# A change to a kernel

A Trainium2 kernel in raw Bass. Each change is traced through the code before it is run; then its result is given, and at the end why.

## The inputs

From the reference program:

~~~python
kernel_name = 'mk_xattn_ffn_d2_seqx_r8_62f09e'
~~~

The reference program's inputs, by name, type and shape:

~~~text
x: float32 [16, 128, 256]
ctx_2048: float32 [16, 128, 256]
L0_xattn_w: float32 [256]
L0_xattn_u: float32 [256]
L0_ffn_gate_w: float32 [16, 256]
L0_ffn_w13: float32 [16, 352, 256]
L0_ffn_w2: float32 [16, 256, 176]
L0_ffn_sw13: float32 [704, 256]
L0_ffn_sw2: float32 [256, 352]
L1_ffn_weight: float32 [256, 256]
L1_ffn_scale: float32 [256]
~~~

## The kernel

This version passes the check below. Parts that the changes do not touch are left out, as marked.

~~~python
from contextlib import ExitStack
import concourse.bass as bass
from concourse import mybir
F32 = mybir.dt.float32
F32R = mybir.dt.float32r
F16 = mybir.dt.float16
ALU = mybir.AluOpType
ACT = mybir.ActivationFunctionType
AX_X = mybir.AxisListType.X
P = 128
BATCH, POS, FEAT = 16, 128, 256
HALF = FEAT // P
BB = 4
BLOCKS = BATCH // BB
# ... lines 15 to 19 left out
CH = POS // HEADS
PAIRS = HEADS // 2
STACK = 6 * CH
LN_EPS = 1e-5
BALL_EPS = 1e-7
MAX_NORM = 0.99
NEG = -1e38
CLAMP = 60.0
W_SCALE = 64.0
# ... lines 29 to 45 stand in the diff
    return [(n, slot - wkv_start(n)) for n in range(BLOCKS) if 0 <= slot - wkv_start(n) < SLOTS]
def route_parts():
    parts, landed, had = [], [], [0, 0, 0]
    for r in range(ROUTED * BLOCKS):
        j = r % ROUTED
        cuts = []
        row = j * P
        while row < (j + 1) * P:
            e = row // INNER
            end = min((e + 1) * INNER, (j + 1) * P)
            cuts.append((e, row - j * P, end - j * P))
            row = end
        had[r % 3] += len(cuts)
        parts.append(cuts)
        landed.append(16 * had[r % 3])
    return parts, landed
def bank_uses():
# ... lines 63 to 91 stand in the diff
    misc_no, score_no = bank_uses()
    score_of = {no: key for key, no in score_no.items()}
    parts, parts_in = route_parts()
    c_scratch = nc.dram_tensor("c_scratch", (2, EXPERTS, TOK), F32, kind="Internal").ap()
    q_scratch = nc.dram_tensor("q_scratch", (2, 2, P, FEAT), F32, kind="Internal").ap()
    m_scratch = nc.dram_tensor("m_scratch", (2, HEADS, FEAT), F32, kind="Internal").ap()
    with ExitStack() as ctx:
        def sb(name, shape, dt=F32):
            return ctx.enter_context(nc.sbuf_tensor(name, shape, dt))
        def bank(name):
            return ctx.enter_context(nc.psum_tensor(name, [P, 512], F32))
        w13_hi = sb("w13_hi", [P, TILES, 2, HALF, P], F16)
        w13_lo = sb("w13_lo", [P, TILES, 2, HALF, P], F16)
        w2_hi = sb("w2_hi", [P, TILES, FEAT], F16)
        w2_lo = sb("w2_lo", [P, TILES, FEAT], F16)
        gw = sb("gw", [P, HALF, EXPERTS])
        gw_hi = sb("gw_hi", [P, HALF, EXPERTS], F16)
        gw_lo = sb("gw_lo", [P, HALF, EXPERTS], F16)
        arena = sb("arena", [P, 9 * FEAT])
        stage = [arena[:, 3 * FEAT * i:3 * FEAT * (i + 1)] for i in range(3)]
        ysb = arena[:, 0:HALF * TOK].rearrange("p (h t) -> p h t", h=HALF)
        kraw = arena[0:STACK, 4 * FEAT:8 * FEAT].rearrange("p (a k) -> p a k", a=PAIRS)
        vb = arena[:, 8 * FEAT:9 * FEAT].rearrange("p (h t) -> p h t", h=HALF)
        eye_sb = sb("eye_sb", [P, P])
        wu = sb("wu", [P, HALF, 2])
        ffn_sb = sb("ffn_sb", [P, HALF, FEAT])
# ... lines 118 to 124 stand in the diff
        top = sb("top", [P, BB, POS + 1])
        num_s = sb("num_s", [P, BB, POS + 1])
        den_s = sb("den_s", [P, BB, POS + 1])
        keep = sb("keep", [P, BB, POS])
        take = sb("take", [P, BB, POS])
        now = sb("now", [P, BB, POS])
        take_v = sb("take_v", [P, BB, POS])
        now_v = sb("now_v", [P, BB, POS])
        yk = take_v
        stats = sb("stats", [P, BB, 6])
        mv = sb("mv", [P, BB, 2])
        ve = sb("ve", [P, BB])
        rstd = sb("rstd", [P, BB])
# ... lines 138 to 147 left out
        xT_hi = [sb(f"xT_hi{i}", [P, HALF, TOK], F16) for i in range(2)]
        xT_lo = [sb(f"xT_lo{i}", [P, HALF, TOK], F16) for i in range(2)]
# ... lines 150 to 152 left out
        h_hi = [sb(f"h_hi{i}", [P, TOK], F16) for i in range(2)]
        h_lo = [sb(f"h_lo{i}", [P, TOK], F16) for i in range(2)]
        stats3 = sb("stats3", [P, 6])
        mv3 = sb("mv3", [P, 2])
        ve3 = sb("ve3", [P, 1])
        rstd3 = sb("rstd3", [P, 1])
        q = sb("q", [P, FEAT])
        q_hi = sb("q_hi", [P, FEAT], F32R)
        q_lo = sb("q_lo", [P, FEAT], F32R)
        qz = [sb(f"qz{i}", [P, PAIRS, 2 * FEAT], F32R) for i in range(2)]
        ks = [sb(f"ks{i}", [P, PAIRS, FEAT], F32R) for i in range(2)]
        v_hi = sb("v_hi", [P, HALF, HEADS, CH + 1], F16)
        v_lo = sb("v_lo", [P, HALF, HEADS, CH + 1], F16)
# ... lines 166 to 173 stand in the diff
        mv4 = sb("mv4", [P, 2])
        ve4 = sb("ve4", [P, 1])
        rstd4 = sb("rstd4", [P, 1])
        x4n = sb("x4n", [P, FEAT])
        x4T = sb("x4T", [P, HALF, POS])
        fo = sb("fo", [P, FEAT])
        sc = sb("sc", [P, 12])
        gate_ps, up_ps = bank("gate_ps"), bank("up_ps")
        y_ps = [bank("y_ps0"), bank("y_ps1")]
# ... lines 183 to 192 left out
        x_in = sem("x_in")
# ... lines 194 to 200 left out
        exps_ready = sem("exps_ready")
        vs_ready = sem("vs_ready")
        yk_ready = sem("yk_ready")
# ... lines 204 to 219 left out
        pr_hi_ready = sem("pr_hi_ready")
# ... lines 221 to 248 left out
        av_done = sem("av_done")
# ... lines 250 to 252 left out
        misc_written = sem("misc_written")
# ... lines 254 to 259 left out
        stored = sem("stored")
# ... lines 261 to 264 left out
        N_CONSTS = 2
        N_SET = 12
        block = ctx.enter_context(nc.Block())
        @block.sync
        def _(sp):
            def load_const(dst, src):
                sp.dma_start(dst, src).then_inc(consts_in, 16)
            sp.dma_start(wu[:, :, :], decay_bonus).then_inc(early_in, 16)
# ... lines 273 to 283 stand in the diff
                for h in range(HALF):
                    sp.dma_start(vT[:, h, :, :], ctx_feat[BB * n:BB * n + BB, h * P:(h + 1) * P, :].rearrange("b p t -> p b t")).then_inc(v_in, 16)
                if n == 0:
                    load_const(ffn_sb[:, :, :], ffn_w)
                    load_const(ffn_s[:, :], ffn_scale.partition_broadcast(P))
# ... lines 289 to 295 stand in the diff
                    if n >= 2:
                        for i in range(3):
                            last = max(r for r in range(ROUTED * (n - 1)) if r % 3 == i)
                            sp.wait_ge(route_in[i], parts_in[last])
                    sp.dma_start(c_scratch[n % 2], cT[:, :]).then_inc(route_out, 16)
            def route(slot):
                t = (slot + 3) // 3
                n, j = t // TILES, t % TILES
                if slot % 3 == 0 and 0 <= t < TILES * BLOCKS and j < ROUTED:
# ... lines 305 to 321 left out
            def attention(m, a):
# ... lines 323 to 339 left out
                    sp.dma_start(q_scratch[i, 0], q_hi[:, :].bitcast(F32)).then_inc(q_out[i], 16)
                    sp.wait_ge(q_lo_ready, m + 1)
                    sp.dma_start(q_scratch[i, 1], q_lo[:, :].bitcast(F32)).then_inc(q_out[i], 16)
                if a == 4:
                    sp.wait_ge(q_out[i], 32 * (m // 2 + 1))
                    if m >= 2:
                        sp.wait_ge(score_written, score_no[("exp", m - 2, 7)])
                    for row, part, head, col in ((0, 0, 0, 0), (16, 1, 0, 0), (64, 0, 0, 0),
# ... lines 348 to 354 stand in the diff
                    sp.dma_start(m_scratch[i], shift[:, :].bitcast(F32)).then_inc(shift_out, 16)
                    sp.wait_ge(shift_out, 16 * (m + 1))
                    for half in range(2):
                        sp.dma_start(qz[i][STACK + half:STACK + half + 1, :, half * FEAT:(half + 1) * FEAT].bitcast(F32),
# ... lines 359 to 365 stand in the diff
                for m, a in attn_steps(slot):
                    attention(m, a)
                for n, w in wkv_steps(slot):
                    wkv(n, w)
            sp.wait_ge(stored, 16 * BATCH)
        @block.gpsimd
        def _(pool):
            nc.gpsimd.memset(neg_half[:, :], -0.5).then_inc(consts_set, 1)
# ... lines 374 to 383 left out
            def norm_scale(var_ready, no, dst, src, width, rstd_ready):
                pool.wait_ge(var_ready, no)
                nc.gpsimd.tensor_tensor(dst, src, neg_half[:, 0:width], ALU.pow).then_inc(rstd_ready, 1)
            def moe(slot):
                t, r = slot // 3, slot % 3
                if r == 2 and 0 <= t < TILES * BLOCKS:
# ... lines 390 to 397 left out
                    nc.gpsimd.tensor_tensor(w2_lo[:, j, :], stage[j % 3][:, 2 * FEAT:3 * FEAT], w2_hi[:, j, :],
                                            ALU.subtract).then_inc(w2_lo_ready, 1)
            def attention(m, a):
                i = m % 2
                if a == 0:
                    norm_scale(var3_ready, m + 1, rstd3[:, :], ve3[:, :], 1, rstd3_ready)
                if a == 1:
                    pool.wait_ge(q_hi_ready, m + 1)
# ... lines 406 to 443 stand in the diff
                            pool.wait_ge(v_in, 32 * (n + 1))
                        pool.wait_ge(exps_ready, 3 * c + 3)
                        nc.gpsimd.tensor_tensor(take_v[:, :, :], take[:, :, :], vT[:, h, :, :], ALU.mult).then_inc(vs_ready, 1)
                        nc.gpsimd.tensor_tensor(now_v[:, :, :], now[:, :, :], vT[:, h, :, :], ALU.mult).then_inc(vs_ready, 1)
            for slot in range(FIRST_SLOT, LAST_SLOT + 1):
                moe(slot)
                weights(slot)
                for m, a in attn_steps(slot):
                    attention(m, a)
                for n, w in wkv_steps(slot):
                    wkv(n, w)
        @block.scalar
        def _(act):
            def moe(slot):
                t, r = slot // 3, slot % 3
                if 0 <= t < TILES * BLOCKS:
# ... lines 460 to 464 left out
                    if r == 2:
# ... lines 466 to 468 left out
                        nc.scalar.activation(h_hi[t % 2][:, :], hb[t % 2][:, :], ACT.Copy).then_inc(h_hi_ready, 1)
                n = slot // SLOTS - 1
                if 0 <= n < BLOCKS and slot % SLOTS == 2:
# ... lines 472 to 474 left out
                    for c in range(HALF):
                        nc.scalar.activation(ysb[:, c, :], y_ps[c][:, :], ACT.Copy,
                                             scale=1.0 / (H_SCALE * W_SCALE)).then_inc(y_copied, 1)
            def weights(slot):
                if slot % 3 == 0 and 0 <= slot // 3 + 3 < TILES:
                    j = slot // 3 + 3
                    act.wait_ge(stage_in[j % 3], 16 * (j // 3 + 1))
                    nc.scalar.activation(w13_hi[:, j, :, :, :].rearrange("p a b c -> p (a b c)"),
                                         stage[j % 3][:, 0:2 * FEAT], ACT.Copy, scale=W_SCALE).then_inc(w13_hi_ready, 1)
                    act.wait_ge(w13_lo_ready, j + 1)
                    nc.scalar.activation(w2_hi[:, j, :], stage[j % 3][:, 2 * FEAT:3 * FEAT], ACT.Copy).then_inc(w2_hi_ready, 1)
            def attention(m, a):
                i = m % 2
                if a == 1:
                    act.wait_ge(q_ready, m + 1)
                    if m >= 1:
                        act.wait_ge(q_out[(m - 1) % 2], 32 * ((m - 1) // 2 + 1))
                    nc.scalar.activation(q_hi[:, :], q[:, :], ACT.Copy).then_inc(q_hi_ready, 1)
                if a == 2:
                    act.wait_ge(kraw_in, 16 * (m + 1))
# ... lines 495 to 538 stand in the diff
                        nc.scalar.activation(keep[:, :, :], keep[:, :, :], ACT.Exp, bias=wu[:, h, 0:1]).then_inc(exps_ready, 1)
# ... lines 540 to 554 stand in the diff
                    nc.scalar.activation(cT[:, :], misc_ps[0:EXPERTS, :], ACT.Copy).then_inc(misc_read, 1)
            act.wait_ge(early_in, 16 * N_EARLY)
            nc.scalar.activation(gw_hi[:, :, :], gw[:, :, :], ACT.Copy, scale=W_SCALE).then_inc(gate_w_hi, 1)
            for slot in range(FIRST_SLOT, LAST_SLOT + 1):
                moe(slot)
                weights(slot)
                for m, a in attn_steps(slot):
                    attention(m, a)
# ... lines 563 to 565 left out
        def _(dve):
# ... lines 567 to 571 left out
            def norm_stats(xs, st, mean_var, var_eps, var_ready):
                for b, xb in enumerate(xs):
                    ins = nc.vector.bn_stats(st[b], xb)
                link(ins)
                for b in range(len(xs)):
                    ins = nc.vector.bn_aggr(mean_var[b], st[b])
                link(ins)
                nc.vector.tensor_scalar(var_eps[0], var_eps[1], LN_EPS, None, ALU.add).then_inc(var_ready, 1)
            def moe(slot):
                t, r = slot // 3, slot % 3
                if 0 <= t < TILES * BLOCKS:
# ... lines 583 to 595 left out
                        if t >= 2:
                            dve.wait_ge(h_lo_ready, t - 1)
                        if j < ROUTED:
                            nc.vector.tensor_tensor(hb[t % 2][:, :], t1[:, :], up_ps[:, :], ALU.mult).then_inc(h_ready, 1)
                        else:
                            nc.vector.scalar_tensor_tensor(hb[t % 2][:, :], t1[:, :], ROUTE_SCALE, up_ps[:, :], ALU.mult,
                                                           ALU.mult).then_inc(h_ready, 1)
                n = slot // SLOTS - 1
# ... lines 604 to 610 stand in the diff
            def weights(slot):
                if slot % 3 == 0 and 0 <= slot // 3 + 3 < TILES:
                    j = slot // 3 + 3
                    dve.wait_ge(stage_in[j % 3], 16 * (j // 3 + 1))
                    part = stage[j % 3][:, 2 * FEAT:3 * FEAT]
                    nc.vector.tensor_scalar(part, part, W_SCALE, None, ALU.mult)
                    dve.wait_ge(w13_hi_ready, j + 1)
                    nc.vector.scalar_tensor_tensor(w13_lo[:, j, :, :, :].rearrange("p a b c -> p (a b c)"),
                                                   stage[j % 3][:, 0:2 * FEAT], W_SCALE,
# ... lines 620 to 626 stand in the diff
                    dve.wait_ge(rstd3_ready, m + 1)
                    if m >= 1:
                        dve.wait_ge(q_lo_ready, m)
                    nc.vector.tensor_scalar(q[:, :], xb, mv3[:, 0:1], rstd3[:, 0:1], ALU.subtract, ALU.mult).then_inc(q_ready, 1)
                if a == 3:
# ... lines 632 to 662 stand in the diff
                    nc.vector.tensor_tensor(fo[:, :], misc_ps[:, 0:FEAT], ffn_s[:, :], ALU.mult).then_inc(misc_read, 1)
# ... lines 664 to 676 stand in the diff
                    link(nc.vector.tensor_scalar(sc[:, 8:9], sc[:, 7:8], BALL_EPS, None, ALU.max))
                    link(nc.vector.reciprocal(sc[:, 9:10], sc[:, 8:9]))
                    link(nc.vector.tensor_scalar(sc[:, 10:11], sc[:, 9:10], MAX_NORM, 1.0, ALU.mult, ALU.min))
# ... lines 680 to 692 stand in the diff
                if w == 0:
                    dve.wait_ge(x_in, 16 * (n + 1))
                    block_norm(n, 0)
                if w == 1:
                    if n >= 1:
                        dve.wait_ge(misc_written, misc_no[("x2", n - 1, 1)])
# ... lines 699 to 706 stand in the diff
                        dve.wait_ge(misc_read, misc_no[("k", n, h)])
                        for b in range(BB):
                            ins = nc.vector.tensor_tensor_scan(top[:, b, 1:POS + 1], wu[:, h, 0:1].to_broadcast([P, POS]),
# ... lines 710 to 775 stand in the diff
                    link(nc.vector.tensor_reduce(small[:, 2, :], route[:, :, :], AX_X, ALU.add))
                    link(nc.vector.tensor_scalar(small[:, 2, :], small[:, 2, :], 1e-20, None, ALU.add))
                    link(nc.vector.reciprocal(small[:, 3, :], small[:, 2, :]))
                    link(nc.vector.tensor_scalar(small[:, 3, :], small[:, 3, :], ROUTE_SCALE, None, ALU.mult))
                    nc.vector.tensor_tensor(route[:, :, :], route[:, :, :],
                                            small[:, 3, :].unsqueeze(2).to_broadcast([P, BB, EXPERTS]), ALU.mult).then_inc(route_set, 1)
            for i in range(2):
                nc.vector.memset(ks[i][STACK:P, :, :].bitcast(F32), 1.0).then_inc(consts_set, 1)
# ... lines 784 to 786 left out
            for slot in range(FIRST_SLOT, LAST_SLOT + 1):
# ... lines 788 to 794 left out
        def _(pe):
            def misc_free(key):
                if misc_no[key] > 1:
                    pe.wait_ge(misc_read, misc_no[key] - 1)
# ... lines 799 to 810 left out
            def down(t):
# ... lines 812 to 817 left out
                for c in range(HALF):
                    cols = slice(c * P, (c + 1) * P)
                    nc.tensor.matmul(y_ps[c][:, :], w2_hi[:, j, cols], h_hi[t % 2][:, :], start=(j == 0), stop=False)
                    nc.tensor.matmul(y_ps[c][:, :], w2_lo[:, j, cols], h_hi[t % 2][:, :], start=False, stop=False)
                    ins = nc.tensor.matmul(y_ps[c][:, :], w2_hi[:, j, cols], h_lo[t % 2][:, :], start=False,
                                           stop=(j == TILES - 1))
                ins.then_inc(y_done, 1)
            def moe(slot):
                t, r = slot // 3, slot % 3
                n, j = t // TILES, t % TILES
                if 0 <= t < TILES * BLOCKS:
                    if r == 0:
                        if j == 0:
                            pe.wait_ge(misc_read, misc_no[("x2", n, 1)])
# ... lines 832 to 840 left out
                if r == 2 and 0 <= t - 1 < TILES * BLOCKS:
                    down(t - 1)
                b = slot // SLOTS - 1
                if 0 <= b < BLOCKS and slot % SLOTS == 4:
                    pe.wait_ge(y_copied, 2 * (b + 1))
                    for bb in range(BB):
                        for c in range(HALF):
                            col = (bb % 2) * FEAT + c * P
                            ins = nc.tensor.transpose(y_ps[bb // 2][:, col:col + P], ysb[:, c, bb * P:(bb + 1) * P], eye_sb[:, :])
# ... lines 850 to 857 stand in the diff
                        pe.wait_ge(ks_ready, m + 1)
                    score_free(("max", m, v))
                    for half in range(2):
                        col = half * FEAT + tt * P
# ... lines 862 to 883 stand in the diff
                        if m >= 1:
                            pe.wait_ge(att_ready, m)
                    pe.wait_ge(pr_lo_ready, 8 * m + e + 1)
                    for half in range(2):
                        h = p + PAIRS * half
                        for tt in range(HALF):
                            cols = slice(half * FEAT + tt * P, half * FEAT + (tt + 1) * P)
# ... lines 891 to 912 stand in the diff
                        ins = nc.tensor.matmul(misc_ps[:, 0:FEAT], x4T[:, h, :], ffn_sb[:, h, :], start=(h == 0), stop=(h == HALF - 1))
# ... lines 914 to 938 stand in the diff
                    for b in range(BB):
                        for k in range(HALF):
                            tok = slice(b * P, (b + 1) * P)
                            for xt, wt in ((xT_hi, gw_hi), (xT_lo, gw_hi), (xT_hi, gw_lo)):
                                ins = nc.tensor.matmul(misc_ps[:, b * EXPERTS:(b + 1) * EXPERTS], xt[i][:, k, tok], wt[:, k, :],
# ... lines 944 to 950 stand in the diff
                        ins = nc.tensor.transpose(misc_ps[0:EXPERTS, b * P:(b + 1) * P], route[:, b, :], eye_sb[:, :])
                    ins.then_inc(misc_written, 1)
            pe.wait_ge(early_in, 16 * N_EARLY)
            pe.wait_ge(consts_in, 16 * N_CONSTS)
            pe.wait_ge(consts_set, N_SET)
            for slot in range(FIRST_SLOT, LAST_SLOT + 1):
                moe(slot)
                for m, a in attn_steps(slot):
# ... lines 959 to 999 left out
~~~

## The check

Each version is built for the chip and then run in the instruction-level simulator with its race detector on. The run must end, and the outputs must be finite and agree with the reference within bounds. A version can fail by a data race, a semaphore race, a deadlock, NaN or inf, wrong values, a read of memory that it has not written, or a refusal by the build. The simulator fills memory that was never written with NaN and refuses most reads of bytes that still belong to an earlier tile.

## Change 1, to the kernel above

~~~diff
--- before.py
+++ after.py
@@ -29,17 +29,21 @@
 H_SCALE = 8.0
 ROUTE_SCALE = H_SCALE * 0.5 / (W_SCALE * W_SCALE)
 SLOTS = 3 * TILES
-WKV_START = 23 - SLOTS
-WKV_HALF = 13
-ATTN_GAP = 18
+WKV_START = 6 - SLOTS
+K_TURN, HALVES, HALF_GAP, Y_TURN = 3, 6, 16, 18
+X2_NORM, X2_TURN, GATE, TOP, ROUTE = 42, 46, 51, 53, 60
+ATTN_GAP, ATTN_LAST_GAP = 18, 18
+MAXIMA, SHIFT, EXPS, VALUES, VALUES_OUT, ATT_TURN, X4_TURN, FFN = 8, 17, 22, 25, 34, 35, 39, 41
+V_SPLIT = 16
 FIRST_SLOT = WKV_START
-ATTN_LAST = 38
+ATTN_LAST = FFN + 6
 ROUTED = EXPERTS * INNER // P
-LAST_SLOT = SLOTS * BLOCKS + 5 + ATTN_GAP * (BB - 1) + ATTN_LAST
+LAST_SLOT = SLOTS * BLOCKS + 5 + ATTN_LAST_GAP * (BB - 1) + ATTN_LAST
 def wkv_start(n):
     return WKV_START + SLOTS * n
 def attn_start(m):
-    return SLOTS * (m // BB + 1) + 5 + ATTN_GAP * (m % BB)
+    gap = ATTN_LAST_GAP if m // BB == BLOCKS - 1 else ATTN_GAP
+    return SLOTS * (m // BB + 1) + 5 + gap * (m % BB)
 def attn_steps(slot):
     return [(m, slot - attn_start(m)) for m in range(BATCH) if 0 <= slot - attn_start(m) <= ATTN_LAST]
 def wkv_steps(slot):
@@ -63,29 +67,29 @@
     misc, score = {}, {}
     for slot in range(FIRST_SLOT, LAST_SLOT + 1):
         for m, a in attn_steps(slot):
-            if 6 <= a < 14:
-                score[("max", m, a - 6)] = len(score) + 1
-            if a == 14:
+            if MAXIMA <= a < MAXIMA + 8:
+                score[("max", m, a - MAXIMA)] = len(score) + 1
+            if a == SHIFT:
                 misc[("shift", m)] = len(misc) + 1
-            if 18 <= a < 26:
-                score[("exp", m, a - 18)] = len(score) + 1
-            if a == 29:
+            if EXPS <= a < EXPS + 8:
+                score[("exp", m, a - EXPS)] = len(score) + 1
+            if a == ATT_TURN:
                 misc[("att", m)] = len(misc) + 1
-            if a == 32:
+            if a == X4_TURN:
                 misc[("x4", m)] = len(misc) + 1
-            if a == 33:
+            if a == FFN:
                 misc[("ffn", m)] = len(misc) + 1
         for n, w in wkv_steps(slot):
             for h in range(HALF):
-                if w == 3 + h:
+                if w == K_TURN + h:
                     misc[("k", n, h)] = len(misc) + 1
-                if w == 16 + WKV_HALF * h:
+                if w == HALVES + Y_TURN + HALF_GAP * h:
                     misc[("y", n, h)] = len(misc) + 1
-                if w == 33 + 2 * h:
+                if w == X2_TURN + 2 * h:
                     misc[("x2", n, h)] = len(misc) + 1
-            if w == 38:
+            if w == GATE:
                 misc[("gate", n)] = len(misc) + 1
-            if w == 46:
+            if w == ROUTE:
                 misc[("route", n)] = len(misc) + 1
     return misc, score
 def build(nc, x, ctx_feat, ctx_heads, experts, gate_w, decay_bonus, ffn_w, ffn_scale, eye, out):
@@ -118,7 +122,7 @@
         ffn_s = sb("ffn_s", [P, FEAT])
         neg_half = sb("neg_half", [P, BB])
         pos_half = sb("pos_half", [P, 1])
-        res = [sb(f"res{i}", [P, BB, FEAT]) for i in range(3)]
+        res = [sb(f"res{i}", [P, BB, FEAT]) for i in range(BLOCKS)]
         xn = sb("xn", [P, BB, FEAT])
         vT = sb("vT", [P, HALF, BB, POS])
         kT = [sb(f"kT{h}", [P, BB, POS]) for h in range(HALF)]
@@ -166,8 +170,8 @@
         mx = sb("mx", [P, HALF, HEADS])
         shift = sb("shift", [HEADS, FEAT], F32R)
         pr = [sb(f"pr{i}", [P, 2 * FEAT]) for i in range(2)]
-        pr_hi = [sb(f"pr_hi{i}", [P, 2 * FEAT], F16) for i in range(2)]
-        pr_lo = [sb(f"pr_lo{i}", [P, 2 * FEAT], F16) for i in range(2)]
+        pr_hi = [sb(f"pr_hi{i}", [P, 2 * FEAT], F16) for i in range(4)]
+        pr_lo = [sb(f"pr_lo{i}", [P, 2 * FEAT], F16) for i in range(4)]
         rsum = sb("rsum", [P, HALF * HEADS])
         att = sb("att", [P, HALF, POS])
         stats4 = sb("stats4", [P, 6])
@@ -273,11 +277,7 @@
             sp.dma_start(eye_sb[:, :], eye).then_inc(early_in, 16)
             sp.dma_start(gw[:, :, :], gate_w).then_inc(early_in, 16)
             def load(n):
-                if n >= 3:
-                    sp.wait_ge(stored, 16 * BB * (n - 2))
-                sp.dma_start(res[n % 3][:, :, :], x[BB * n:BB * n + BB].rearrange("b t c -> t b c")).then_inc(x_in, 16)
-                if n >= 3:
-                    sp.wait_ge(x_in, 16 * (n - 2))
+                sp.dma_start(res[n][:, :, :], x[BB * n:BB * n + BB].rearrange("b t c -> t b c")).then_inc(x_in, 16)
                 if n >= 1:
                     sp.wait_ge(v_in, 32 * n)
                     sp.wait_ge(vs_ready, 4 * n)
@@ -289,7 +289,7 @@
             def wkv(n, w):
                 if w == 0:
                     load(n)
-                if w == 47:
+                if w == ROUTE + 1:
                     sp.wait_ge(misc_read, misc_no[("route", n)])
                     if n >= 1:
                         sp.wait_ge(route_out, 16 * n)
@@ -348,7 +348,7 @@
                                                  (32, 0, 4, FEAT), (48, 1, 4, FEAT), (80, 0, 4, FEAT)):
                         src = q_scratch[i, part, head * CH:(head + PAIRS) * CH, :].rearrange("(p c) t -> c p t", c=CH)
                         sp.dma_start(qz[i][row:row + CH, :, col:col + FEAT].bitcast(F32), src).then_inc(qz_in[i], 16)
-                if a == 15:
+                if a == SHIFT + 1:
                     sp.wait_ge(misc_read, misc_no[("shift", m)])
                     if m >= 2:
                         sp.wait_ge(shift_in, 32 * (m - 1))
@@ -359,7 +359,7 @@
                                      m_scratch[i:i + 1, half * PAIRS:(half + 1) * PAIRS, :]).then_inc(shift_in, 16)
                 if a == ATTN_LAST:
                     sp.wait_ge(res_ready, m + 1)
-                    sp.dma_start(out[m], res[(m // BB) % 3][:, m % BB, :]).then_inc(stored, 16)
+                    sp.dma_start(out[m], res[m // BB][:, m % BB, :]).then_inc(stored, 16)
             for slot in range(FIRST_SLOT, LAST_SLOT + 1):
                 weights(slot)
                 route(slot)
@@ -406,38 +406,38 @@
                     if m >= 1:
                         pool.wait_ge(q_out[(m - 1) % 2], 32 * ((m - 1) // 2 + 1))
                     nc.gpsimd.tensor_tensor(q_lo[:, :], q[:, :], q_hi[:, :].bitcast(F32), ALU.subtract).then_inc(q_lo_ready, 1)
-                if a == 10:
+                if a == V_SPLIT:
                     pool.wait_ge(v_hi_ready, 2 * (m + 1))
                     for st in range(HALF):
                         ins = nc.gpsimd.tensor_tensor(v_lo[:, st, :, 0:CH], vb[:, st, :].rearrange("p (h c) -> p h c", h=HEADS),
                                                       v_hi[:, st, :, 0:CH], ALU.subtract)
                     ins.then_inc(v_ready, 1)
-                if 19 <= a < 27:
-                    e = a - 19
+                if EXPS + 1 <= a < EXPS + 9:
+                    e = a - EXPS - 1
                     pool.wait_ge(pr_hi_ready, 8 * m + e + 1)
-                    if 8 * m + e >= 2:
-                        pool.wait_ge(av_done, 8 * m + e - 1)
-                    nc.gpsimd.tensor_tensor(pr_lo[e % 2][:, :], pr[e % 2][:, :], pr_hi[e % 2][:, :],
+                    if 8 * m + e >= 4:
+                        pool.wait_ge(av_done, 8 * m + e - 3)
+                    nc.gpsimd.tensor_tensor(pr_lo[e % 4][:, :], pr[e % 2][:, :], pr_hi[e % 4][:, :],
                                             ALU.subtract).then_inc(pr_lo_ready, 1)
-                if a == 30:
+                if a == ATT_TURN + 1:
                     norm_scale(var4_ready, m + 1, rstd4[:, :], ve4[:, :], 1, rstd4_ready)
-                if a == 35:
+                if a == FFN + 2:
                     pool.wait_ge(square_ready, m + 1)
                     nc.gpsimd.tensor_tensor(sc[:, 1:2], sc[:, 0:1], pos_half[:, :], ALU.pow).then_inc(norm_ready, 1)
             def wkv(n, w):
                 if w == 0:
                     norm_scale(var_ready, 2 * n + 1, rstd[:, :], ve[:, :], BB, rstd_ready)
-                if w == 30:
+                if w == X2_NORM:
                     norm_scale(var_ready, 2 * n + 2, rstd[:, :], ve[:, :], BB, rstd_ready)
                 for h in range(HALF):
                     c = 2 * n + h
-                    if w == 7 + WKV_HALF * h:
+                    if w == HALVES + 1 + HALF_GAP * h:
                         pool.wait_ge(top_ready, c + 1)
                         nc.gpsimd.tensor_tensor(keep[:, :, :], top[:, :, 0:POS], top[:, :, 1:POS + 1],
                                                 ALU.subtract).then_inc(gaps_ready, 1)
                         nc.gpsimd.tensor_tensor(take[:, :, :], kT[h][:, :, :], top[:, :, 1:POS + 1],
                                                 ALU.subtract).then_inc(gaps_ready, 1)
-                    if w == 9 + WKV_HALF * h:
+                    if w == HALVES + 3 + HALF_GAP * h:
                         if c == 0:
                             pool.wait_ge(v_in, 32)
                         elif h == 0:
@@ -495,44 +495,44 @@
                     if m >= 2:
                         act.wait_ge(score_written, score_no[("exp", m - 2, 7)])
                     nc.scalar.activation(ks[i][0:STACK, :, :], kraw, ACT.Copy).then_inc(ks_hi_ready, 1)
-                if a == 14:
+                if a == SHIFT:
                     act.wait_ge(misc_written, misc_no[("shift", m)])
                     if m >= 1:
                         act.wait_ge(shift_out, 16 * m)
                     nc.scalar.activation(shift[:, :], misc_ps[0:HEADS, 0:FEAT], ACT.Copy, scale=-1.0).then_inc(misc_read, 1)
-                if 18 <= a < 26:
-                    e = a - 18
+                if EXPS <= a < EXPS + 8:
+                    e = a - EXPS
                     no = score_no[("exp", m, e)]
                     act.wait_ge(score_written, no)
                     if 8 * m + e >= 2:
                         act.wait_ge(pr_lo_ready, 8 * m + e - 1)
                     nc.scalar.activation(pr[e % 2][:, :], score_ps[no % 2][:, :], ACT.Exp, scale=1.0 / CH).then_inc(exp_read, 1)
                     act.wait_ge(exp_read, 8 * m + e + 1)
-                    if 8 * m + e >= 2:
-                        act.wait_ge(av_done, 8 * m + e - 1)
-                    nc.scalar.activation(pr_hi[e % 2][:, :], pr[e % 2][:, :], ACT.Copy).then_inc(pr_hi_ready, 1)
-                if a == 10:
+                    if 8 * m + e >= 4:
+                        act.wait_ge(av_done, 8 * m + e - 3)
+                    nc.scalar.activation(pr_hi[e % 4][:, :], pr[e % 2][:, :], ACT.Copy).then_inc(pr_hi_ready, 1)
+                if a == V_SPLIT:
                     act.wait_ge(vb_in, 16 * (m + 1))
                     if m >= 1:
                         act.wait_ge(av_done, 8 * m)
                     for st in range(HALF):
                         nc.scalar.activation(v_hi[:, st, :, 0:CH], vb[:, st, :].rearrange("p (h c) -> p h c", h=HEADS),
                                              ACT.Copy).then_inc(v_hi_ready, 1)
-                if a == 32:
+                if a == X4_TURN:
                     act.wait_ge(misc_written, misc_no[("x4", m)])
                     nc.scalar.activation(x4T[:, :, :], misc_ps[:, 0:FEAT].rearrange("p (h t) -> p h t", h=HALF),
                                          ACT.Copy).then_inc(misc_read, 1)
-                if a == 36:
+                if a == FFN + 3:
                     act.wait_ge(norm1_ready, m + 1)
                     nc.scalar.activation(sc[:, 3:4], sc[:, 2:3], ACT.Tanh).then_inc(tanh1_ready, 1)
             def wkv(n, w):
                 for h in range(HALF):
                     c = 2 * n + h
-                    if w == 3 + h:
+                    if w == K_TURN + h:
                         act.wait_ge(misc_written, misc_no[("k", n, h)])
                         nc.scalar.activation(kT[h][:, :, :], misc_ps[:, :].rearrange("p (b t) -> p b t", b=BB),
                                              ACT.Copy).then_inc(misc_read, 1)
-                    if w == 8 + WKV_HALF * h:
+                    if w == HALVES + 2 + HALF_GAP * h:
                         if c == 0:
                             act.wait_ge(early_in, 16 * N_EARLY)
                         act.wait_ge(gaps_ready, 2 * c + 2)
@@ -540,15 +540,15 @@
                         nc.scalar.activation(take[:, :, :], take[:, :, :], ACT.Exp).then_inc(exps_ready, 1)
                         act.wait_ge(own_ready, c + 1)
                         nc.scalar.activation(now[:, :, :], now[:, :, :], ACT.Exp).then_inc(exps_ready, 1)
-                    if w == 33 + 2 * h:
+                    if w == X2_TURN + 2 * h:
                         if n >= 2:
                             act.wait_ge(up_ready, TILES * (n - 1))
                         act.wait_ge(misc_written, misc_no[("x2", n, h)])
                         nc.scalar.activation(xT_hi[n % 2][:, h, :], misc_ps[:, :], ACT.Copy).then_inc(x2_hi_ready, 1)
-                if w == 38:
+                if w == GATE:
                     act.wait_ge(misc_read, misc_no[("gate", n)])
                     nc.scalar.activation(ex[:, :, :], lg[:, :, :], ACT.Exp, scale=1.0 / W_SCALE).then_inc(logits_exp, 1)
-                if w == 46:
+                if w == ROUTE:
                     act.wait_ge(misc_written, misc_no[("route", n)])
                     if n >= 1:
                         act.wait_ge(route_out, 16 * n)
@@ -604,7 +604,7 @@
                 if 0 <= n < BLOCKS and slot % SLOTS == 4:
                     dve.wait_ge(y_turned, n + 1)
                     for c in range(2):
-                        part = res[n % 3][:, 2 * c:2 * c + 2, :]
+                        part = res[n][:, 2 * c:2 * c + 2, :]
                         ins = nc.vector.tensor_tensor(part, part, y_ps[c][:, :].rearrange("p (b f) -> p b f", b=2), ALU.add)
                     ins.then_inc(y_added, 1)
                     dve.wait_ge(y_added, n + 1)
@@ -620,7 +620,7 @@
                                                    w13_hi[:, j, :, :, :].rearrange("p a b c -> p (a b c)"),
                                                    ALU.mult, ALU.subtract).then_inc(w13_lo_ready, 1)
             def attention(m, a):
-                xb = res[(m // BB) % 3][:, m % BB, :]
+                xb = res[m // BB][:, m % BB, :]
                 if a == 0:
                     norm_stats([xb], [stats3[:, :]], [mv3[:, :]], (ve3[:, :], mv3[:, 1:2]), var3_ready)
                 if a == 1:
@@ -632,31 +632,31 @@
                     dve.wait_ge(ks_hi_ready, m + 1)
                     low = ks[m % 2][64:STACK, :, :]
                     nc.vector.tensor_tensor(low, kraw[64:STACK, :, :], low.bitcast(F32), ALU.subtract).then_inc(ks_ready, 1)
-                if 6 <= a < 14:
-                    v = a - 6
+                if MAXIMA <= a < MAXIMA + 8:
+                    v = a - MAXIMA
                     p, tt = v // 2, v % 2
                     no = score_no[("max", m, v)]
                     dve.wait_ge(score_written, no)
                     dst = mx[:, tt, :].rearrange("q (a p) -> q a p", a=2)[:, :, p]
                     nc.vector.tensor_reduce(dst, score_ps[no % 2][:, :].rearrange("q (a k) -> q a k", a=2), AX_X,
                                             ALU.max).then_inc(max_read, 1)
-                if a == 28:
+                if a == VALUES_OUT:
                     dve.wait_ge(av_done, 8 * (m + 1))
                     link(nc.vector.reciprocal(rsum[:, :], av[:, :, CH]))
                     if m >= 1:
                         dve.wait_ge(misc_written, misc_no[("att", m - 1)])
                     nc.vector.tensor_tensor(att[:, :, :].rearrange("p t (h c) -> p (t h) c", h=HEADS), av[:, :, 0:CH],
                                             rsum[:, :].unsqueeze(2).to_broadcast([P, HALF * HEADS, CH]), ALU.mult).then_inc(att_ready, 1)
-                if a == 29:
+                if a == ATT_TURN:
                     dve.wait_ge(misc_written, misc_no[("att", m)])
                     nc.vector.tensor_tensor(xb, xb, misc_ps[:, 0:FEAT], ALU.add).then_inc(misc_read, 1)
                     dve.wait_ge(misc_read, misc_no[("att", m)])
-                if a == 30:
+                if a == ATT_TURN + 1:
                     norm_stats([xb], [stats4[:, :]], [mv4[:, :]], (ve4[:, :], mv4[:, 1:2]), var4_ready)
-                if a == 31:
+                if a == ATT_TURN + 2:
                     dve.wait_ge(rstd4_ready, m + 1)
                     nc.vector.tensor_scalar(x4n[:, :], xb, mv4[:, 0:1], rstd4[:, 0:1], ALU.subtract, ALU.mult).then_inc(x4_ready, 1)
-                if a == 33:
+                if a == FFN:
                     dve.wait_ge(misc_written, misc_no[("ffn", m)])
                     if m == 0:
                         dve.wait_ge(consts_in, 16 * N_CONSTS)
@@ -664,13 +664,13 @@
                     dve.wait_ge(misc_read, misc_no[("ffn", m)])
                     nc.vector.tensor_tensor_reduce(x4n[:, :], fo[:, :], fo[:, :], 1.0, 0.0, ALU.mult, ALU.add,
                                                    sc[:, 0:1]).then_inc(square_ready, 1)
-                if a == 35:
+                if a == FFN + 2:
                     dve.wait_ge(norm_ready, m + 1)
                     nc.vector.tensor_scalar(sc[:, 2:3], sc[:, 1:2], BALL_EPS, None, ALU.max).then_inc(norm1_ready, 1)
                     dve.wait_ge(norm1_ready, m + 1)
                     link(nc.vector.tensor_scalar(sc[:, 4:5], sc[:, 2:3], BALL_EPS, None, ALU.add))
                     link(nc.vector.reciprocal(sc[:, 5:6], sc[:, 4:5]))
-                if a == 37:
+                if a == FFN + 4:
                     dve.wait_ge(tanh1_ready, m + 1)
                     link(nc.vector.tensor_tensor(sc[:, 6:7], sc[:, 3:4], sc[:, 5:6], ALU.mult))
                     link(nc.vector.tensor_tensor(sc[:, 7:8], sc[:, 1:2], sc[:, 6:7], ALU.mult))
@@ -680,13 +680,13 @@
                     link(nc.vector.tensor_tensor(sc[:, 11:12], sc[:, 10:11], sc[:, 6:7], ALU.mult))
                     nc.vector.scalar_tensor_tensor(xb, fo[:, :], sc[:, 11:12], xb, ALU.mult, ALU.add).then_inc(res_ready, 1)
             def block_norm(n, k):
-                r = res[n % 3]
+                r = res[n]
                 norm_stats([r[:, b, :] for b in range(BB)], [stats[:, b, :] for b in range(BB)],
                            [mv[:, b, :] for b in range(BB)], (ve[:, :], mv[:, :, 1]), var_ready)
             def block_normed(n, k):
                 dve.wait_ge(rstd_ready, 2 * n + k + 1)
                 for b in range(BB):
-                    ins = nc.vector.tensor_scalar(xn[:, b, :], res[n % 3][:, b, :], mv[:, b, 0:1], rstd[:, b:b + 1],
+                    ins = nc.vector.tensor_scalar(xn[:, b, :], res[n][:, b, :], mv[:, b, 0:1], rstd[:, b:b + 1],
                                                   ALU.subtract, ALU.mult)
                 ins.then_inc(xn_ready, 1)
             def wkv(n, w):
@@ -699,8 +699,8 @@
                     block_normed(n, 0)
                 for h in range(HALF):
                     c = 2 * n + h
-                    u = w - WKV_HALF * h
-                    if u == 6:
+                    u = w - HALVES - HALF_GAP * h
+                    if u == 0:
                         if c == 0:
                             dve.wait_ge(early_in, 16 * N_EARLY)
                             dve.wait_ge(consts_set, N_SET)
@@ -710,66 +710,66 @@
                                                                kT[h][:, b, :], NEG, ALU.add, ALU.max)
                         ins.then_inc(top_ready, 1)
                         dve.wait_ge(top_ready, c + 1)
-                    if u == 7:
+                    if u == 1:
                         link(nc.vector.scalar_tensor_tensor(now[:, :, :], kT[h][:, :, :], wu[:, h, 1:2], top[:, :, 0:POS],
                                                             ALU.add, ALU.subtract))
                         nc.vector.tensor_scalar(now[:, :, :], now[:, :, :], CLAMP, None, ALU.min).then_inc(own_ready, 1)
-                    if u == 8:
+                    if u == 3:
                         dve.wait_ge(exps_ready, 3 * c + 3)
                         for b in range(BB):
                             nc.vector.tensor_tensor_scan(den_s[:, b, 1:POS + 1], keep[:, b, :], take[:, b, :], 0.0,
                                                          ALU.mult, ALU.add)
-                    if u == 10:
+                    if u == 5:
                         dve.wait_ge(vs_ready, 2 * c + 2)
                         for b in range(BB):
                             ins = nc.vector.tensor_tensor_scan(num_s[:, b, 1:POS + 1], keep[:, b, :], take_v[:, b, :], 0.0,
                                                                ALU.mult, ALU.add)
                         link(ins)
-                    if u == 11:
+                    if u == 6:
                         if c >= 1:
                             dve.wait_ge(misc_written, misc_no[("y", (c - 1) // 2, (c - 1) % 2)])
                         nc.vector.tensor_tensor(yk[:, :, :], num_s[:, :, 0:POS], now_v[:, :, :], ALU.add)
                         link(nc.vector.tensor_tensor(now[:, :, :], den_s[:, :, 0:POS], now[:, :, :], ALU.add))
-                    if u in (12, 13):
-                        lo = 2 * (u - 12)
+                    if u in (8, 9):
+                        lo = 2 * (u - 8)
                         link(nc.vector.reciprocal(now[:, lo:lo + 2, :], now[:, lo:lo + 2, :]))
-                    if u == 14:
+                    if u == 11:
                         nc.vector.tensor_tensor(yk[:, :, :], yk[:, :, :], now[:, :, :], ALU.mult).then_inc(yk_ready, 1)
-                    if u == 16:
+                    if u == Y_TURN:
                         dve.wait_ge(misc_written, misc_no[("y", n, h)])
-                        part = res[n % 3][:, :, h * P:(h + 1) * P]
+                        part = res[n][:, :, h * P:(h + 1) * P]
                         nc.vector.tensor_tensor(part, part, misc_ps[:, :].rearrange("p (b f) -> p b f", b=BB),
                                                 ALU.add).then_inc(misc_read, 1)
-                if w == 30:
+                if w == X2_NORM:
                     dve.wait_ge(misc_read, misc_no[("y", n, 1)])
                     block_norm(n, 1)
-                if w == 31:
+                if w == X2_NORM + 1:
                     block_normed(n, 1)
                 for h in range(HALF):
-                    if w == 33 + 2 * h:
+                    if w == X2_TURN + 2 * h:
                         dve.wait_ge(x2_hi_ready, 2 * n + h + 1)
                         nc.vector.tensor_tensor(xT_lo[n % 2][:, h, :], misc_ps[:, :], xT_hi[n % 2][:, h, :],
                                                 ALU.subtract).then_inc(misc_read, 1)
-                if w == 38:
+                if w == GATE:
                     dve.wait_ge(misc_written, misc_no[("gate", n)])
                     logits = misc_ps[:, 0:BB * EXPERTS].rearrange("p (b e) -> p b e", b=BB)
                     link(nc.vector.tensor_reduce(lmax[:, :], logits, AX_X, ALU.max))
                     nc.vector.tensor_tensor(lg[:, :, :], logits, lmax[:, :].unsqueeze(2).to_broadcast([P, BB, EXPERTS]),
                                             ALU.subtract).then_inc(misc_read, 1)
-                if w == 40:
+                if w == TOP:
                     dve.wait_ge(logits_exp, n + 1)
                     link(nc.vector.tensor_reduce(small[:, 0, :], ex[:, :, :], AX_X, ALU.add))
                     link(nc.vector.reciprocal(small[:, 1, :], small[:, 0, :]))
                     link(nc.vector.tensor_tensor(probs[:, :, 0:EXPERTS], ex[:, :, :],
                                                  small[:, 1, :].unsqueeze(2).to_broadcast([P, BB, EXPERTS]), ALU.mult))
-                if w == 41:
+                if w == TOP + 1:
                     for b in range(BB):
                         ins = nc.vector.max(top8[:, b, :], probs[:, b, :])
                     link(ins)
                     for b in range(BB):
                         ins = nc.vector.match_replace(rest[:, b, :], top8[:, b, :], probs[:, b, :], 0.0)
                     link(ins)
-                if w == 42:
+                if w == TOP + 2:
                     if n >= 1:
                         dve.wait_ge(misc_written, misc_no[("route", n - 1)])
                     link(nc.vector.tensor_tensor(route[:, :, :], probs[:, :, 0:EXPERTS], rest[:, :, 0:EXPERTS], ALU.subtract))
@@ -850,8 +850,8 @@
                     ins.then_inc(y_turned, 1)
             def attention(m, a):
                 i = m % 2
-                if 6 <= a < 14:
-                    v = a - 6
+                if MAXIMA <= a < MAXIMA + 8:
+                    v = a - MAXIMA
                     p, tt = v // 2, v % 2
                     if v == 0:
                         pe.wait_ge(qz_in[i], 96 * (m // 2 + 1))
@@ -862,22 +862,22 @@
                         ins = nc.tensor.matmul(score_ps[score_no[("max", m, v)] % 2][:, half * FEAT:(half + 1) * FEAT], qz[i][0:STACK, p, col:col + P],
                                                ks[i][0:STACK, p, :], start=True, stop=True)
                     ins.then_inc(score_written, 1)
-                if a == 14:
+                if a == SHIFT:
                     misc_free(("shift", m))
                     pe.wait_ge(max_read, 8 * (m + 1))
                     for tt in range(HALF):
                         ins = nc.tensor.transpose(misc_ps[0:HEADS, tt * P:(tt + 1) * P], mx[:, tt, :], eye_sb[:, :])
                     ins.then_inc(misc_written, 1)
-                if 18 <= a < 26:
-                    e = a - 18
+                if EXPS <= a < EXPS + 8:
+                    e = a - EXPS
                     p, st = e // 2, e % 2
                     if e == 0:
                         pe.wait_ge(shift_in, 32 * (m + 1))
                     score_free(("exp", m, e))
                     nc.tensor.matmul(score_ps[score_no[("exp", m, e)] % 2][:, :], ks[i][0:STACK + 2, p, st * P:(st + 1) * P], qz[i][0:STACK + 2, p, :],
                                      start=True, stop=True).then_inc(score_written, 1)
-                if 20 <= a < 28:
-                    e = a - 20
+                if VALUES <= a < VALUES + 8:
+                    e = a - VALUES
                     p, st = e // 2, e % 2
                     if e == 0:
                         pe.wait_ge(v_ready, m + 1)
@@ -891,22 +891,22 @@
                             dst = av[:, tt * HEADS + h, :]
                             for pt, vt in ((pr_hi, v_hi), (pr_hi, v_lo), (pr_lo, v_hi)):
                                 first = e == 0 and half == 0 and tt == 0 and pt is pr_hi and vt is v_hi
-                                ins = nc.tensor.matmul(dst, pt[e % 2][:, cols], vt[:, st, h, :], start=first,
+                                ins = nc.tensor.matmul(dst, pt[e % 4][:, cols], vt[:, st, h, :], start=first,
                                                        stop=(e == 7 and pt is pr_lo), skip_group_check=True)
                     ins.then_inc(av_done, 1)
-                if a == 29:
+                if a == ATT_TURN:
                     misc_free(("att", m))
                     pe.wait_ge(att_ready, m + 1)
                     for tt in range(HALF):
                         ins = nc.tensor.transpose(misc_ps[:, tt * P:(tt + 1) * P], att[:, tt, :], eye_sb[:, :])
                     ins.then_inc(misc_written, 1)
-                if a == 32:
+                if a == X4_TURN:
                     misc_free(("x4", m))
                     pe.wait_ge(x4_ready, m + 1)
                     for h in range(HALF):
                         ins = nc.tensor.transpose(misc_ps[:, h * P:(h + 1) * P], x4n[:, h * P:(h + 1) * P], eye_sb[:, :])
                     ins.then_inc(misc_written, 1)
-                if a == 33:
+                if a == FFN:
                     misc_free(("ffn", m))
                     pe.wait_ge(misc_read, misc_no[("x4", m)])
                     for h in range(HALF):
@@ -914,25 +914,25 @@
                     ins.then_inc(misc_written, 1)
             def wkv(n, w):
                 for h in range(HALF):
-                    if w == 3 + h:
+                    if w == K_TURN + h:
                         misc_free(("k", n, h))
                         pe.wait_ge(xn_ready, 2 * n + 1)
                         for b in range(BB):
                             ins = nc.tensor.transpose(misc_ps[:, b * P:(b + 1) * P], xn[:, b, h * P:(h + 1) * P], eye_sb[:, :])
                         ins.then_inc(misc_written, 1)
-                    if w == 16 + WKV_HALF * h:
+                    if w == HALVES + Y_TURN + HALF_GAP * h:
                         misc_free(("y", n, h))
                         pe.wait_ge(yk_ready, 2 * n + h + 1)
                         for b in range(BB):
                             ins = nc.tensor.transpose(misc_ps[:, b * P:(b + 1) * P], yk[:, b, :], eye_sb[:, :])
                         ins.then_inc(misc_written, 1)
-                    if w == 33 + 2 * h:
+                    if w == X2_TURN + 2 * h:
                         misc_free(("x2", n, h))
                         pe.wait_ge(xn_ready, 2 * n + 2)
                         for b in range(BB):
                             ins = nc.tensor.transpose(misc_ps[:, b * P:(b + 1) * P], xn[:, b, h * P:(h + 1) * P], eye_sb[:, :])
                         ins.then_inc(misc_written, 1)
-                if w == 38:
+                if w == GATE:
                     misc_free(("gate", n))
                     pe.wait_ge(gate_w_lo, 1)
                     i = n % 2
@@ -944,7 +944,7 @@
                                                        start=(k == 0 and xt is xT_hi and wt is gw_hi),
                                                        stop=(k == HALF - 1 and wt is gw_lo))
                     ins.then_inc(misc_written, 1)
-                if w == 46:
+                if w == ROUTE:
                     misc_free(("route", n))
                     pe.wait_ge(route_set, n + 1)
                     for b in range(BB):
~~~

### Trace

1. The hunks, in order.
 - Constants: `HALF_GAP` 16 replaces `WKV_HALF` 13, `Y_TURN` is 18 after a half's start (formerly 10 after it), attention steps move, `ATTN_LAST` is 47, and `WKV_START` is 6 - SLOTS.
 - `bank_uses`: misc and score numbers follow the new steps.
 - Buffers: `res` has 4 entries, `pr_hi` and `pr_lo` have 4 each.
 - sync: `load` drops the `stored` and `x_in` waits; the `c_scratch` and shift steps are renamed, and the output store reads `res[m // BB]`.
 - gpsimd: `V_SPLIT` is 16, `pr_lo` is indexed by e % 4 with `av_done` lag 4, and the halves move.
 - scalar: the same for `pr_hi`, `v_hi` and the wkv steps.
 - vector: `res[n]`, and a new u table (0, 1, 3, 5, 6, 8, 9, 11, 18).
 - tensor: steps renamed, values run at 25..32 with `pt[e % 4]`.

2. `load`: four `res` entries serve BLOCKS = 16 / 4 = 4 blocks, so no entry is written by a second load, and the `stored` wait has nothing to protect. Can the wait `x_in >= 16*(n+1)` be met by two loads in flight? Before load(n+1), SP waits at w = 61 for `misc_read` of ("route", n), which follows DVE's use of block n. The loads are one at a time.

3. Four-deep `pr_hi`. With g = 8m + e, ACT writes slot g % 4 after `av_done >= g - 3`, which is the count after use g - 4. At g = 4 the wait is for 1, at g = 5 for 2, and at g = 127 for 124. Pool's `pr_lo` uses the same count. Pool's reading of old `pr_hi` is covered by `pr_lo_ready >= g - 1`. `pr` stays two deep, under that same wait. PE's `pt[e % 4]` agrees, since 8 is a multiple of 4. At attention step 26 ACT needs value 0, which PE does at step 25 from Pool's step 23; no cycle there.

4. Attention overlap at gap 18. Values of m-1 end at step 32, which is step 14 of m, before V_SPLIT at 16; ACT still waits `av_done >= 8 * m`. `mx` is rewritten at step 8 of m+1 (step 26 of m), after the shift transpose at 17, through PE order and `score_written`; the Trainium skill's TensorE page states that MATMULs start and complete in program order. Exps 4..7 of m interleave with maxima 0..3 of m+1; the numbers in `bank_uses` follow the same m-ascending order. The body of `score_free` is left out. `shift_in`: the DMA of m+1 waits on its shift read, issued after PE met `32 * (m + 1)` at step 22, so the two sets do not mix.

5. The wkv halves. c = 0 has u = w - 6, c = 1 has u = w - 22. For block 0 the table by w is:
 - c = 0: top 6, own 7, gaps 7, exps 8, take_v 9, den 9, num 11, yk add 12, reciprocals 14 and 15, yk multiply 17, y turn 24.
 - c = 1: top 22, own and gaps 23, exps 24, take_v 25, den 25, num 27, yk add 28.
 The y turn of c = 0 now falls after own of c = 1. Before, it was at w = 16 and own of c = 1 was at w = 20.

6. Buffers shared by the halves. `top` for c = 1 is written at w = 22: its old readers were finished, since DVE waited `exps_ready >= 3` at w = 9, behind `gaps_ready`. `keep` and `take`: Pool waits `top_ready >= 2`, which DVE raises after its c = 0 scans. `now`: its last c = 0 reader is DVE's multiply at w = 17, followed by the wait on `top_ready`. These hold.

7. `take_v`, which is also `yk` (`yk = take_v`). For c = 0 PE reads it in `nc.tensor.transpose(misc_ps[:, b * P:(b + 1) * P], yk[:, b, :], eye_sb[:, :])` at w = 24, after `yk_ready >= 1`. For c = 1 Pool overwrites it in `nc.gpsimd.tensor_tensor(take_v[:, :, :], take[:, :, :], vT[:, h, :, :], ALU.mult)` at w = 25. What orders the write after the read? Pool's waits there, with c = 1 and h = 1, skip both `v_in` branches and leave `pool.wait_ge(exps_ready, 3 * c + 3)`, that is 6.

8. Following `exps_ready` = 6 back: ACT at w = 24 waits `gaps_ready >= 4` and `own_ready >= 2`. `gaps_ready` comes from Pool at w = 23, which waited `top_ready >= 2` (DVE, w = 22). `own_ready` comes from DVE at w = 23. DVE's first wait for the y transpose is `dve.wait_ge(misc_written, misc_no[("y", n, h)])` at u == Y_TURN, w = 24, after own was issued. Its other one, at u == 6 for c = 1, comes at w = 28. ACT's earlier misc waits are for the two k turns at w = 3 and 4. So no wait in this chain depends on PE having read `yk`.

9. Could other work on Pool or ACT supply the order? Block 0 runs w = 25 at slot 31 - SLOTS. wkv reaches w = 61, and its `c_scratch` store precedes the routing loads at slot -3, so SLOTS is well above 62 and this slot is far below -9. Moe has t < 0, weights has j < 0, and no attention step exists yet. Nothing else is queued. The `misc_free` wait stands on PE alone and holds PE back, not Pool.

10. In the old arrangement DVE waited for the c = 0 turn at w = 16 before raising `own_ready` at w = 20, so Pool's chain did include PE's read. The new `Y_TURN` of 18 exceeds `HALF_GAP` + 1 = 17 and removes that. In ordinary timing PE may well finish first, but a delayed PE would transpose c = 1 products. It recurs in each block. The next block's c = 0 write is safe, since DVE met y(n, 1) at w = 40.

11. Remaining places. X2 norm at 42 follows the y of h = 1 at 40. x2 turns at 46 and 48, gate 51, top 53..55 and route 60 remain in dependency order. Growth is 4096 B for `res` and 4 * 1024 B for the pr buffers, 8 KiB per partition; the total cannot be formed, because several allocations are left out. Operands keep their dtypes and memories.

12. Forecast: the unordered pair is PE's read of `yk` and Pool's write of `take_v`, on the first block. No deadlock was found ahead of it, and the remaining doubt is the unseen space total and whether the detector flags a pair that timing keeps apart. A data race is the expected first failure.

Verdict before the run: it fails with a data race (chance of passing: 14 in 100).

### Result

The version failed with a data race.

~~~text
RaceCondition: Single-core race (core 0)
WRITE(take_v) without proper synchronization with prior op READ(take_v) which is PE instruction #9, but this WRITE is only synchronized with PE instructions through #8.
Prior Instruction I-6310 :  PE Matmult wait:S[yk_ready]>=1 out=[dt.float32@misc_ps_set:[[512, 128], [1, 128]]] in=[dt.float32@eye_sb_set:[[128, 128], [1, 128]], dt.float32@take_v_set:[[512, 128], [1, 128]]] start_tensor_calc=True stop_tensor_calc=True is_transpose=True tile_size=(128, 128) tile_position=(0, 0) 
Current Instruction I-976 :  PL TensorTensor wait:S[exps_ready]>=6 out=[dt.float32@take_v_set:[[512, 128], [1, 512]]] in=[dt.float32@take_set:[[512, 128], [1, 512]], dt.float32@vT_set+512:[[1024, 128], [1, 512]]] op=AluOpType.mult  update:S[vs_ready]++1
~~~

## Trying a fix

Steps 7 to 10 found this: I-6310 is PE's `yk` transpose, I-976 Pool's `take_v` product, whose `exps_ready` >= 6 reaches PE only through #8, while the read is #9. Pool must wait for turn c - 1; this keeps `Y_TURN` 18 and `HALF_GAP` 16.

~~~diff
--- before.py
+++ after.py
@@ -444,4 +444,6 @@
                             pool.wait_ge(v_in, 32 * (n + 1))
                         pool.wait_ge(exps_ready, 3 * c + 3)
+                        if c >= 1:
+                            pool.wait_ge(misc_written, misc_no[("y", (c - 1) // 2, (c - 1) % 2)])
                         nc.gpsimd.tensor_tensor(take_v[:, :, :], take[:, :, :], vT[:, h, :, :], ALU.mult).then_inc(vs_ready, 1)
                         nc.gpsimd.tensor_tensor(now_v[:, :, :], now[:, :, :], vT[:, h, :, :], ALU.mult).then_inc(vs_ready, 1)
~~~

For c = 1 Pool at w = 25 now waits for the turn that PE issues at w = 24, whose input DVE finishes at w = 17, so no cycle appears. For h = 0 the turn belongs to the previous block. `misc_written` is raised by PE in order, so its count names the right transpose. No space is added. The remaining risk is a later fault that the first block hid, likely in attention overlap or a left-out wait. Chance of passing: 77 in 100.

The patched version passed the check.

The pass confirms the missing wait as the fault and shows no second one behind it; the patched version was not run on a chip. The patch cures it, keeping `Y_TURN` and `HALF_GAP`. It also orders more than the pair: `now_v`, written next, waits for the turn too. For h = 0 it adds no order, by step 10. A DVE wait for that turn ahead of `own_ready` would order the pair too; it was not run, and whether it stays clear of a deadlock in later blocks rests on left-out lines.

## Why change 1 failed

The deciding rule is in the Trainium skill's architecture overview: engines run in parallel and synchronize only through semaphores, and unsynced access to the same memory is a real hazard. A smaller slot number on another engine is no such link.

On a chip, a late tensor engine could transpose the second half's products; not run.

The trace in hindsight. Steps 7 and 8 decided it and hold: they name the pair and follow `exps_ready` back without meeting the first y turn. Step 10 names correctly what protected the old order.

Step 10's "It recurs in each block" was not tested: the failing run stopped at the first pair, and in later blocks ACT and Pool also carry `moe` work, whose waits are partly left out and might order it. Step 9 likewise leans on left-out bodies, though the message bears it out for block 0.

The failing run settles both doubts of step 12: the build found space, and the detector flags the pair.

To carry over. When a schedule change moves a read of a reused buffer, or the next write of it on another engine, under whatever names, trace the writer's semaphore chain back and check that some link still waits for that read to finish.
